# A change to a kernel

A Trainium2 kernel in raw Bass. Each change is traced through the code before it is run; then its result is given, and at the end why.

## The inputs

From the reference program:

~~~python
kernel_name = 'mk_metaformer_d1_conv_nhwc768_r4_6bacf0'
_drawn_inputs = setup_inputs
def setup_inputs(seed: int=0):
    np.random.seed(seed)
    _w = jnp.asarray
    def _rec_inputs():
        import jax
        import jax.numpy as jnp
        _gk = jax.random.key(seed)
        x = -0.0005963 + 1.001 * jax.random.normal(jax.random.fold_in(_gk, 1), (4, 32, 32, 192), jnp.float32)
        return x
    x = _rec_inputs()
    def _L0_conv_setup():
        import jax, jax.numpy as jnp
        import numpy as np
        B, H, W, DIM, HEADS = (4, 32, 32, 192, 12)
        HD = DIM // HEADS
        key = jax.random.key(seed)
        ks = jax.random.split(key, 5)
        return {'x': jax.random.normal(ks[0], (B, H, W, DIM), jnp.float32), 'qkv_w': jax.random.normal(ks[1], (3 * DIM, DIM), jnp.float32) * 0.02, 'qkv_b': jnp.zeros((3 * DIM,), jnp.float32), 'proj_w': jax.random.normal(ks[2], (DIM, DIM), jnp.float32) * 0.02, 'proj_b': jnp.zeros((DIM,), jnp.float32), 'rel_pos_h': jax.random.normal(ks[3], (2 * H - 1, HD), jnp.float32) * 0.02, 'rel_pos_w': jax.random.normal(ks[4], (2 * W - 1, HD), jnp.float32) * 0.02}
    _L0_conv_all = _L0_conv_setup()
    _L0_conv_in = {k: v for k, v in _L0_conv_all.items() if k in ('qkv_w', 'qkv_b', 'proj_w', 'proj_b', 'rel_pos_h', 'rel_pos_w')}
    del _L0_conv_all
    def _L0_ffn_setup():
        import jax, jax.numpy as jnp
        import numpy as np
        NUM_EXPERT = 8
        TOP_K = 1
        key = jax.random.key(seed)
        ks = jax.random.split(key, 6)
        B, S, D, E, F = (8, 512, 192, 8, 469)
        scale = 0.02
        return {'x': jax.random.normal(ks[0], (B, S, D), dtype=jnp.float32), 'Wg': jax.random.normal(ks[1], (E, D), dtype=jnp.float32) * scale, 'bg': jnp.zeros((E,), dtype=jnp.float32), 'W1': jax.random.normal(ks[2], (E, F, D), dtype=jnp.float32) * scale, 'W2': jax.random.normal(ks[3], (E, F, D), dtype=jnp.float32) * scale, 'W3': jax.random.normal(ks[4], (E, D, F), dtype=jnp.float32) * scale}
    _L0_ffn_all = _L0_ffn_setup()
    _L0_ffn_in = {k: v for k, v in _L0_ffn_all.items() if k in ('Wg', 'bg', 'W1', 'W2', 'W3')}
    del _L0_ffn_all
    return {'x': x, 'L0_conv_qkv_w': _L0_conv_in['qkv_w'], 'L0_conv_qkv_b': _L0_conv_in['qkv_b'], 'L0_conv_proj_w': _L0_conv_in['proj_w'], 'L0_conv_proj_b': _L0_conv_in['proj_b'], 'L0_conv_rel_pos_h': _L0_conv_in['rel_pos_h'], 'L0_conv_rel_pos_w': _L0_conv_in['rel_pos_w'], 'L0_ffn_Wg': _L0_ffn_in['Wg'], 'L0_ffn_bg': _L0_ffn_in['bg'], 'L0_ffn_W1': _L0_ffn_in['W1'], 'L0_ffn_W2': _L0_ffn_in['W2'], 'L0_ffn_W3': _L0_ffn_in['W3']}
def setup_inputs(seed=0):
    import zlib
    import numpy as np
    out = dict(_drawn_inputs(seed))
    spreads = {'L0_conv_qkv_b': (0.0, 0.326), 'L0_conv_proj_b': (0.0, 0.1), 'L0_ffn_bg': (0.0, 0.79)}
    factors = {'L0_conv_qkv_w': 8.0,
     'L0_conv_rel_pos_h': 8.0,
     'L0_conv_rel_pos_w': 8.0,
     'L0_ffn_Wg': 3.602,
     'L0_ffn_W1': 3.376,
     'L0_ffn_W2': 3.343,
     'L0_ffn_W3': 3.348}
    for name, (base, spread) in spreads.items():
        noise = np.random.default_rng([zlib.crc32(name.encode()), seed]).standard_normal(out[name].shape)
        drawn = base * np.exp(spread * noise) if base else spread * noise
        out[name] = jnp.asarray(drawn.astype(out[name].dtype))
    for name, factor in factors.items():
        out[name] = (out[name] * factor).astype(out[name].dtype)
    return out
~~~

## The kernel

This version passes the check below. Parts that the changes do not touch are left out, as marked.

~~~python
from contextlib import ExitStack
import concourse.bass as bass
from concourse import mybir
F32 = mybir.dt.float32
F16 = mybir.dt.float16
I32 = mybir.dt.int32
U32 = mybir.dt.uint32
ALU = mybir.AluOpType
ACT = mybir.ActivationFunctionType
AX = mybir.AxisListType.X
P = 128
B, H, W, D = 4, 32, 32, 192
HEADS, HD = 12, 16
N = H * W
T = B * N
TT = T // P
C = D // 2
BH = B * HEADS
HALF = 512
STEPS = T // HALF
# ... lines 21 to 27 stand in the diff
    pass
class Step:
    def __init__(self, n, group, slot, total, known):
        self.n, self.group, self.slot, self.total, self.known = n, group, slot, total, known
    def before(self, k):
        return not self.known or self.n >= k
    def after(self, k):
        return not self.known or self.n + k < self.total
def steps(engine, total, unroll, body):
    groups = total // unroll
    for j in range(unroll):
        body(Step(j, 0, j, total, True))
    if groups > 2:
        with engine.Fori(1, groups - 1) as g:
            for j in range(unroll):
                body(Step(unroll * g + j, g, j, total, False))
    for n in range(max(unroll, unroll * (groups - 1)), total):
        body(Step(n, n // unroll, n % unroll, total, True))
RUN = 4
# ... lines 47 to 51 left out
def project(nc, g):
    R = 2 * H - 1
    GROUPS = 3
# ... lines 55 to 58 left out
    RING, PER = 4, 4
    QS, QN = H // PER, N // PER
    with ExitStack() as ctx:
        sb = lambda name, shape, dt=F32: ctx.enter_context(nc.sbuf_tensor(name, shape, dt))
        sem = lambda name: ctx.enter_context(nc.semaphore(name))
# ... lines 64 to 67 left out
        ones = sb("ones_rows", [P, HALF], F16)
        stats = sb("stats", [P, TT, 6])
# ... lines 70 to 77 stand in the diff
        rel_tiles = g.weights[:, 0:2 * B * N].bitcast(F16).rearrange("p (t b n) -> p t b n", t=4, b=B)
# ... lines 79 to 92 stand in the diff
        qk_ready, hi_done, lo_done = sem("qk_ready"), sem("hi_done"), sem("lo_done")
        v_ready, v_copied = sem("v_ready"), sem("v_copied")
# ... lines 95 to 177 left out
        def _(pool):
            nc.gpsimd.memset(ones[:], 1.0).then_inc(ones_set, 1)
# ... lines 180 to 186 stand in the diff
                    pool.wait_ge(xt_ps_ready, 2 * n - 2)
                for i in range(TPS):
                    t = n * TPS + i
                    nc.gpsimd.tensor_scalar(xn[:, n % 2, i, :], g.x_sb[:, t, :], rstd[:, t:t + 1], shift[:, t:t + 1],
                                            ALU.mult, ALU.add).then_inc(xn_next, 1)
# ... lines 192 to 276 left out
        def _(act):
# ... lines 278 to 315 left out
            for n in range(STEPS):
# ... lines 317 to 319 left out
                high_products(n, 1)
# ... lines 321 to 331 stand in the diff
                if n == 1:
# ... lines 333 to 419 left out
    for at, src in ((0, k_hi), (K_LO, k_lo), (LOWER, k_hi)):
# ... lines 421 to 423 left out
        for at, src in ((0, (q_hi, q_lo)[i]), (LOWER, (q_lo, q_hi)[i])):
            sp.dma_start(q[at:at + HD, 2 * i:2 * i + 2, :], copies(src, 2)).then_inc(inc, 16)
def load_positions(sp, g, head, slot):
    q, inc = g.q_side[slot], g.loaded[slot]
    for i in range(2):
        quarters = slice(2 * i, 2 * i + 2)
        for part in range(2):
            at = LOWER if part != i else 0
# ... lines 432 to 437 stand in the diff
ROWS = MAX_ROW + 1
LOADS = 16
def attention(nc, g):
    SLOTS = B
    QUARTERS = 4
    QN = N // QUARTERS
    PAIR_TILES = KT // 2
# ... lines 445 to 451 stand in the diff
        sb = lambda name, shape, dt=F32: ctx.enter_context(nc.sbuf_tensor(name, shape, dt))
        sem = lambda name: ctx.enter_context(nc.semaphore(name))
        q_side, k_side, loaded, consts_loaded = g.q_side, g.k_side, g.loaded, g.att_consts_loaded
        values = [sb(f"values{j}", [P, KT, 2 * HD]) for j in range(SLOTS)]
        probs = sb("probs", [P, RING, HALF])
        neg_max = sb("neg_max", [P, 2, KT], F16)
# ... lines 458 to 487 stand in the diff
            return s.group + (s.slot + ahead) // SLOTS
        block = ctx.enter_context(nc.Block())
        @block.sync
        def _(sp):
# ... lines 492 to 499 left out
            for part in range(2):
                for j in range(2):
                    sp.wait_ge(g.rel_stored[part][j], 16 * (HEADS // 4))
            def step(s):
                if s.after(3):
# ... lines 505 to 520 stand in the diff
                    pool.wait_ge(max_t_ready, n - 1)
                pool.sem_inc(turn, 1)
                copies = neg_max[:, j % 2, :].rearrange("p (o t) -> p o t", o=1).broadcast_to([P, QUARTERS, KT])
                nc.gpsimd.tensor_copy(max_copies[:, j % 2, :, :], copies).then_inc(max_repeated, 1)
            repeat_max(0, 0, False)
# ... lines 526 to 534 stand in the diff
                instruction.then_inc(split, 1)
                pool.wait_ge(split, done[0])
# ... lines 537 to 557 left out
            consts += [(w[0][:], src[0:C, :]), (w[1][0:C, :], src[C:D, :]), (w[1][C:C + 1, :], g.proj_b)]
# ... lines 559 to 581 stand in the diff
                    c = n - TAILS_FROM - LEAD
# ... lines 583 to 595 left out
        def _(pe):
# ... lines 597 to 607 left out
            def bank_free(s, at):
                at, back = at - BANKS, 0
                while True:
                    if at < 0:
                        at, back = at + TURN, 1
                        if not s.before(1):
# ... lines 614 to 623 stand in the diff
                pe.wait_ge(max_repeated, n + 1)
                nc.tensor.matmul(max_t_ps, max_copies[:, j % 2, :, :].rearrange("p q t -> p (q t)"), ident16[:],
                                 start=True, stop=True).then_inc(max_t_ready, 1)
            def scores(s, u, i):
                k, tile = GROUP * u + i, 2 * u + i // 2
                bank_free(s, turn_of(k))
                queries = q_side[slot(s)][:, tile // 2, (i % 2) * HALF:(i % 2 + 1) * HALF]
                for at in range(0, P, COLS):
                    last = nc.tensor.matmul(ring_ps[turn_of(k) % BANKS][at:at + COLS, :], k_side[slot(s)][:, tile * P + at:tile * P + at + COLS],
                                            queries, start=True, stop=True, skip_group_check=True, tile_position=(0, at))
                last.then_inc(scores_ready, 1)
            def weighted_values(n, j, u):
                pe.wait_ge(exp_done, 2 * KT * n + GROUP * u + GROUP)
                for i in range(2):
                    tile = 2 * u + i
                    for quarter in range(QUARTERS):
                        queries = slice(quarter % 2 * QN, (quarter % 2 + 1) * QN)
                        last = nc.tensor.matmul(out_ps[quarter * 2 * HD:(quarter + 1) * 2 * HD, :], values[j][:, tile, :],
                                                probs[:, u % 2 * GROUP + 2 * i + quarter // 2, queries],
# ... lines 643 to 656 stand in the diff
                    raw_scores(n, n, t, KT * n + t >= 2)
                if n == 0:
                    transpose_max(0, 0)
            def step(s):
                for u in range(PAIR_TILES):
# ... lines 662 to 674 left out
                    if u == 0 and s.before(1):
                        weighted_values(s.n - 1, slot(s, -1), PAIR_TILES - 1)
# ... lines 677 to 695 stand in the diff
            def copy_max(n, j, fills):
                act.wait_ge(max_t_ready, n + 1)
# ... lines 698 to 708 stand in the diff
                    for i in range(GROUP):
                        k = GROUP * u + i
                        if i == 0 and (s.before(1) or u >= 2):
                            act.wait_ge(group_done, PAIR_TILES * s.n + u - 1)
# ... lines 713 to 723 stand in the diff
                dve.wait_ge(raw_ready, KT * n + t + 1)
# ... lines 725 to 740 stand in the diff
            def step(s):
                for u in range(PAIR_TILES):
                    for i in range(2):
                        if u == 0 and s.after(1):
# ... lines 745 to 754 stand in the diff
CHUNKS = [(c * FC, min(FC, F - c * FC)) for c in range(-(-F // FC))]
W3 = len(CHUNKS) * D
FFN_TILES = T // FT + EXPERTS - 1
# ... lines 758 to 764 left out
S = 3
R = 2 * S
def gate(nc, g):
    LAG = 3
    ROOTS = ((0, 2), (2, 4), (4, 6), (6, 7), (7, 8))
    BANKS, SLOTS = 3, 3
# ... lines 771 to 773 left out
    with ExitStack() as ctx:
# ... lines 775 to 781 stand in the diff
        mean, shift = sb("mean2", [P, TT]), sb("shift2", [P, TT])
        var, rstd, tmp = sb("var2", [P, TT]), sb("rstd2", [P, TT]), sb("tmp2", [P, TT])
        tn = sb("tn", [P, SLOTS, TPS, D])
# ... lines 785 to 796 stand in the diff
        tn_hi_done, tn_lo_done, tails_doubled = sem("tn_hi_done"), sem("tn_lo_done"), sem("tails_doubled")
        x1_stored, tn_stored = sem("x1_stored"), [sem(f"tn_stored{j}") for j in range(SLOTS)]
# ... lines 799 to 801 left out
        def wait_normalized(engine, s):
            if s < STEPS - 1:
                engine.wait_ge(tn_ready, s + 1)
            else:
                engine.wait_ge(last_ready, TPS)
# ... lines 807 to 812 stand in the diff
                sp.dma_start(g.token_tiles[:, tiles, AT_X:ROW], g.x_sb[:, tiles, :]).then_inc(x1_stored, 16)
            def store_normalized(s):
                sp.wait_ge(tails_doubled, s + 1)
                sp.dma_start(g.token_tiles[:, TPS * s:TPS * (s + 1), 0:AT_X],
                             parts[:, s % SLOTS].rearrange("p t q d -> p t (q d)").bitcast(F32)).then_inc(tn_stored[s % SLOTS], 16)
# ... lines 818 to 823 stand in the diff
            for j in range(SLOTS):
                sp.wait_ge(tn_stored[j], 16 * len(range(j, STEPS, SLOTS)))
            sp.wait_ge(experts_loaded, 16 * (EXPERTS // 2))
        @block.gpsimd
# ... lines 828 to 833 stand in the diff
                    pool.wait_ge(tn_hi_done, s - SLOTS + 1)
                    pool.wait_ge(tn_lo_done, s - SLOTS + 1)
                for i in range(TPS):
                    t = TPS * s + i
                    last = nc.gpsimd.tensor_scalar(tn[:, s % SLOTS, i, :], g.x_sb[:, t, :], rstd[:, t:t + 1], shift[:, t:t + 1], ALU.mult, ALU.add)
                last.then_inc(tn_ready, 1)
# ... lines 840 to 843 left out
            for b in range(2, STEPS + LAG + 1):
                if b >= LAG + 1:
# ... lines 846 to 870 stand in the diff
                pe.wait_ge(tails_doubled, s + 1)
# ... lines 872 to 879 left out
            def gates(s):
                pe.wait_ge(tt_ready, 2 * s + 2)
                for i in range(TPS):
# ... lines 883 to 886 left out
                    nc.tensor.matmul(high, top_lo, w16[0][:, 0:EXPERTS], start=False, stop=False, skip_group_check=True)
# ... lines 888 to 898 stand in the diff
                    turn_normalized(b - LAG - 1)
                if b == LAG + 2:
                    pe.wait_ge(gate_split, 6)
                if b >= LAG + 2:
# ... lines 903 to 916 stand in the diff
                tiles = slice(TPS * first, TPS * last)
                nc.scalar.activation(rstd[:, tiles], var[:, tiles], ACT.Sqrt).then_inc(root_done, 1)
            def copy_normalized(s):
                for c in range(2):
# ... lines 921 to 923 left out
                    nc.scalar.activation(tt[c][:, s % 2, :], tt_ps[c][:], ACT.Copy).then_inc(tt_ready, 1)
            def split_high(s):
                wait_normalized(act, s)
                if s >= SLOTS:
# ... lines 928 to 937 stand in the diff
                    split_high(b - LAG)
                if b >= LAG + 1:
# ... lines 940 to 947 stand in the diff
            nc.vector.tensor_copy(w16[1][:, EXPERTS:], g.gate_w[1][:]).then_inc(gate_split, 1)
            dve.wait_ge(gate_split, 3)
            nc.vector.tensor_tensor(w16[0][:, EXPERTS:], g.gate_w[0][:], w16[0][:, 0:EXPERTS], ALU.subtract).then_inc(gate_split, 1)
            nc.vector.tensor_tensor(w16[1][TAIL:P, 0:EXPERTS], g.gate_w[1][TAIL:P, :], w16[1][TAIL:P, EXPERTS:], ALU.subtract).then_inc(gate_split, 1)
# ... lines 952 to 967 left out
            def take_root(r):
                first, last = ROOTS[r]
                dve.wait_ge(stats_done, TPS * last)
                inverse_root(nc, dve, stats, mean, var, rstd, shift, tmp, EPS_FFN, chain, root, root_done, shift_done,
                             tiles=slice(TPS * first, TPS * last), calls=r)
            for b in range(STEPS + LAG + 1):
                if LAG + 1 <= b < STEPS:
# ... lines 975 to 980 stand in the diff
                    split_low(b - LAG)
# ... lines 982 to 1002 left out
def inverse_root(nc, dve, stats, mean, var, rstd, shift, tmp, eps, chain, root, root_done, shift_done, tiles=slice(0, TT), calls=0):
# ... lines 1004 to 1026 left out
def route(nc, g):
    E = EXPERTS
    FULL = T // FT
    LT = 8
    with ExitStack() as ctx:
        sb = lambda name, shape, dt=F32: ctx.enter_context(nc.sbuf_tensor(name, shape, dt))
        sem = lambda name: ctx.enter_context(nc.semaphore(name))
# ... lines 1034 to 1036 left out
        over, tiles, ends, before = sb("over", [P, E, FULL]), sb("tiles", [P, E]), sb("ends", [P, E]), sb("before_", [P, E])
        passed, experts_f, slot_f, slot = sb("passed", [P, FFN_TILES, E]), sb("experts_f", [P, FFN_TILES]), sb("slot_f", [P, TT]), sb("slot", [P, TT], I32)
# ... lines 1039 to 1045 left out
        group_ready, group_scaled, placed, found_ready = sem("group_ready"), sem("group_scaled"), sem("placed"), sem("found_ready")
# ... lines 1047 to 1114 left out
def experts(nc, g):
    with ExitStack() as ctx:
        sb = lambda name, shape, dt=F32: ctx.enter_context(nc.sbuf_tensor(name, shape, dt))
        sem = lambda name: ctx.enter_context(nc.semaphore(name))
# ... lines 1119 to 1128 left out
        psum = lambda name, shape, dt=F32: ctx.enter_context(nc.psum_tensor(name, shape, dt))
# ... lines 1130 to 1138 left out
        turn = sem("turn")
# ... lines 1140 to 1195 left out
            def step(s):
                j = s.slot % S
                pe.wait_ge(top_taken, s.n + 1)
                pe.wait_ge(tail_taken, s.n + 1)
                pe.wait_ge(t_copied, s.n + 1)
                if s.before(S):
                    pe.wait_ge(hid_done, s.n - S + 1)
                hidden(j, 0)
                if s.after(1):
                    transposes(s.n + 1, s.group + (s.slot + 1) // R, (s.slot + 1) % R, True)
                hidden(j, 1)
                if s.before(1):
                    output(s.n - 1, (j - 1) % S, s.before(2))
# ... lines 1209 to 1218 left out
            def step(s):
                act.wait_ge(h_ready, 2 * s.n + 1)
                if s.before(S):
                    act.wait_ge(hid_done, s.n - S + 1)
                j = s.slot % S
                nc.scalar.activation(act_sb[:, j].rearrange("p k t -> p (k t)"), h_ps[j][0][:], ACT.Silu).then_inc(silu_done, 1)
                if s.after(1):
                    copy_t(s.n + 1, (j + 1) % S, s.before(2))
                act.wait_ge(hid_done, s.n + 1)
                if s.before(S):
                    act.wait_ge(y_ready, s.n - S + 1)
                nc.scalar.activation(hid_hi[:, j].rearrange("p k t -> p (k t)"), hid[:, j].rearrange("p k t -> p (k t)"), ACT.Copy).then_inc(hid_hi_done, 1)
# ... lines 1231 to 1251 left out
            def step(s):
                j, two = s.slot % S, (s.slot + 2) % S
                if s.after(2):
                    e = expert_of(s.n + 2)
                dve.wait_ge(silu_done, s.n + 1)
                dve.wait_ge(h_ready, 2 * s.n + 2)
                if s.before(S):
                    dve.wait_ge(y_ready, s.n - S + 1)
                nc.vector.tensor_tensor(hid[:, j].rearrange("p k t -> p (k t)"), h_ps[j][1][:],
                                        act_sb[:, j].rearrange("p k t -> p (k t)"), ALU.mult).then_inc(hid_done, 1)
                if s.after(2):
                    take_hidden(e, two)
                dve.wait_ge(hid_hi_done, s.n + 1)
                flat = lambda t: t[:, j].rearrange("p k t -> p (k t)")
                nc.vector.tensor_tensor(flat(hid_lo), flat(hid), flat(hid_hi), ALU.subtract).then_inc(hid_lo_done, 1)
                if s.before(1):
                    back = (s.slot - 1) % R
                    add_residual(s.n - 1, back, (s.group - (s.slot == 0)) if s.before(R + 1) else None)
                if s.after(2) and s.before(1):
                    take_output(e, two)
# ... lines 1272 to 1284 left out
    for c, (at, size) in enumerate(CHUNKS):
        rows[:, 0:size, c] = w3[:, at:at + size]
    return rows.reshape(EXPERTS, P, chunks * D)
def constants():
    import numpy as np
    f = np.float32
    E = EXPERTS
# ... lines 1292 to 1307 left out
def build(nc, ins, out):
# ... lines 1309 to 1314 left out
    g.w1_t, g.w2_t, g.w3_rows = ins["w1_t"], ins["w2_t"], ins["w3_rows"]
    g.out_rows = out
    g.qk_split = nc.dram_tensor("qk_split", [2, 2, B * D, N], F16, kind="Internal").ap()
# ... lines 1318 to 1329 stand in the diff
        g.ident16 = sb("ident16", [P, P], F16)
# ... lines 1331 to 1333 left out
        g.gate_loaded, g.w3_stored = (ctx.enter_context(nc.semaphore(name)) for name in ("gate_loaded", "w3_stored"))
        TOPS = (2 * EXPERTS + 1) * FP
        g.weights = sb("expert_weights", [P, TOPS + EXPERTS * FP])
        g.w_top = g.weights[:, 0:2 * EXPERTS * FP].bitcast(F16).rearrange("p (c q f) -> p c q f", q=2, f=FP)
# ... lines 1338 to 1344 stand in the diff
            g.att_consts_loaded = attention_ctx.enter_context(nc.semaphore("att_consts_loaded"))
            g.rel_stored = [[attention_ctx.enter_context(nc.semaphore(f"rel_{part}_stored{j}")) for j in range(2)] for part in ("hi", "lo")]
            project(nc, g)
            attention(nc, g)
        sb = lambda name, shape, dt=F32: ctx.enter_context(nc.sbuf_tensor(name, shape, dt))
# ... lines 1350 to 1359 left out
    turned = lambda a: np.ascontiguousarray(np.swapaxes(np.asarray(a), -1, -2))
# ... lines 1361 to 1377 left out
~~~

## The check

Each version is built for the chip and then run in the instruction-level simulator with its race detector on. The run must end, and the outputs must be finite and agree with the reference within bounds. A version can fail by a data race, a semaphore race, a deadlock, NaN or inf, wrong values, a read of memory that it has not written, or a refusal by the build. The simulator fills memory that was never written with NaN and refuses most reads of bytes that still belong to an earlier tile.

## Change 1, to the kernel above

~~~diff
--- before.py
+++ after.py
@@ -21,7 +21,6 @@
 TPS = HALF // P
 HS = H // 2
 KT = N // P
-VW = HD + 1
 SCALE = HD ** -0.5
 EPS_ATT, EPS_FFN = 1e-6, 1e-5
 class Shared:
@@ -70,8 +69,8 @@
         mean, shift = sb("mean", [P, TT]), sb("shift", [P, TT])
         var, rstd, tmp = sb("var", [P, TT]), sb("rstd", [P, TT]), sb("tmp", [P, TT])
         warm = sb("warm", [P, 1])
-        xn = sb("xn", [P, 2, TPS, D])
-        xt = [sb("xt_hi_top", [P, 2, HALF], F16), sb("xt_lo_top", [P, 2, HALF], F16), sb("xt_tail", [P, 2, HALF], F16)]
+        xn = g.att_t[:, 1, T // 2:T // 2 + 2 * TPS * D].rearrange("p (s t d) -> p s t d", s=2, t=TPS)
+        xt = [tile[:].rearrange("p s n -> p (s n)").bitcast(F16).rearrange("p (s n) -> p s n", s=2) for tile in (g.out_t, g.spread, g.scaled)]
         table, table_hi, table_lo = sb("table", [P, 2 * R]), sb("table_hi", [P, 2 * R], F16), sb("table_lo", [P, 2 * R])
         head_mask = sb("head_mask", [P, GH])
         t_hi, t_lo = sb("table_blocks_hi", [P, 2, R, GH], F16), sb("table_blocks_lo", [P, 2, R, GH], F16)
@@ -79,14 +78,14 @@
         k_tiles = g.weights[:, 2 * B * N:2 * B * N + 4 * HALF].bitcast(F16)
         k_hi, k_lo = (k_tiles[:, 4 * HALF * part:4 * HALF * (part + 1)].rearrange("p (s m n) -> p s m n", s=2, m=2) for part in range(2))
         rel = [[rel_tiles[:, 2 * part + j] for j in range(2)] for part in range(2)]
-        stack = g.att_sb[:].rearrange("p t d -> p (t d)").bitcast(F16).rearrange("p (g n) -> p g n", g=GROUPS)
+        stack = g.att_t[:].rearrange("p c n -> p (c n)").bitcast(F16)[:, 0:GROUPS * T].rearrange("p (g n) -> p g n", g=GROUPS)
         ps = ctx.enter_context(nc.psum_tensor("project_ps", [P, 8, HALF], F32))
         T_PS, QK_PS, V_PS = 0, 2, 5
         x_loaded = [sem(f"x_loaded{c}") for c in range(len(X_CHUNKS))]
         w_loaded, bias_loaded, ident_loaded, table_loaded = sem("w_loaded"), sem("bias_loaded"), sem("ident_loaded"), sem("table_loaded")
         stats_done, chain, root, root_done = sem("stats_done"), sem("att_chain"), sem("att_root"), sem("att_root_done")
         warm_set, shift_done, w_hi_done, w_split = sem("warm_set"), sem("shift_done"), sem("w_hi_done"), sem("w_split")
-        bias_cleared, bias_hi_done, bias_split, v_sb_ones = sem("bias_cleared"), sem("bias_hi_done"), sem("bias_split"), sem("v_sb_ones")
+        bias_cleared, bias_hi_done, bias_split = sem("bias_cleared"), sem("bias_hi_done"), sem("bias_split")
         ones_set, k_scaled = sem("ones_set"), sem("k_scaled")
         table_chain, blocks_ready = sem("table_chain"), sem("blocks_ready")
         xn_first, xn_next, xt_ps_ready, xt_hi_ready, xt_lo_ready = sem("xn_first"), sem("xn_next"), sem("xt_ps_ready"), sem("xt_hi_ready"), sem("xt_lo_ready")
@@ -180,7 +179,6 @@
             nc.gpsimd.memset(bias16[:], 0.0).then_inc(bias_cleared, 1)
             pool.wait_ge(ones_set, 1)
             pool.wait_ge(bias_cleared, 1)
-            nc.gpsimd.memset(g.v_sb[:], 1.0).then_inc(v_sb_ones, 1)
             def normalize(n):
                 pool.wait_ge(shift_done, 2 if n < 4 else 3)
                 if n >= 2:
@@ -321,11 +319,9 @@
                 high_products(n, 2)
                 if n == 0:
                     high_tokens(1)
-                if n == 0:
-                    act.wait_ge(v_sb_ones, 1)
                 for i in range(2):
                     act.wait_ge(v_ready, 2 * n + i + 1)
-                    tiles = g.v_sb[:, n // 2 * HEADS:(n // 2 + 1) * HEADS, n % 2 * 4 + 2 * i:n % 2 * 4 + 2 * i + 2, 0:HD]
+                    tiles = g.v_sb[:, n // 2 * HEADS:(n // 2 + 1) * HEADS, n % 2 * 4 + 2 * i:n % 2 * 4 + 2 * i + 2, :]
                     nc.scalar.activation(tiles.rearrange("p h t d -> p t h d"),
                                          ps[:, V_PS + i, 0:2 * D].rearrange("p (t h d) -> p t h d", t=2, h=HEADS),
                                          ACT.Copy).then_inc(v_copied, 1)
@@ -432,6 +428,37 @@
             rows, cols = (g.rel_split[axis, part, :, head, slot, :].rearrange("(a r) n -> r a n", a=2) for axis in range(2))
             sp.dma_start(q[at + HD:at + HD + HS, quarters, :], rows[:, i:i + 1, :].broadcast_to([HS, 2, N])).then_inc(inc, 16)
             sp.dma_start(q[at + HD + HS:at + HD + 2 * HS, quarters, :], cols).then_inc(inc, 16)
+def store_sums(sp, g, n):
+    sp.wait_ge(g.out_copied, n + 1)
+    sp.dma_start(g.sums_dram[n % 2], g.out_t[HD::2 * HD, n % 2, :]).then_inc(g.sums_stored[n % 2], 16)
+def load_sums(sp, g, n):
+    sp.wait_ge(g.sums_stored[n % 2], 16 * (n // 2 + 1))
+    sp.dma_start(g.sums[:, n % 2, :], g.sums_dram[n % 2].rearrange("q n -> (q n)").rearrange("(p c) -> p c", p=P)).then_inc(g.sums_loaded[n % 2], 16)
+def invert_sums(nc, dve, g, slot, head, reused):
+    dve.wait_ge(g.sums_loaded[slot % 2], 16 * (B // 2 * head + slot // 2 + 1))
+    if reused:
+        dve.wait_ge(g.inverse_stored[slot % 2], 16 * (B // 2 * head + slot // 2))
+    nc.vector.reciprocal(g.inverse[:, slot % 2, :], g.sums[:, slot % 2, :]).then_inc(g.inverted, 1)
+def store_inverse(sp, g, n):
+    sp.wait_ge(g.inverted, n + 1)
+    sp.dma_start(g.inverse_dram[n % 2].rearrange("q n -> (q n)").rearrange("(p c) -> p c", p=P), g.inverse[:, n % 2, :]).then_inc(g.inverse_stored[n % 2], 16)
+def spread_inverse(sp, g, n):
+    sp.wait_ge(g.inverse_stored[n % 2], 16 * (n // 2 + 1))
+    for q in range(4):
+        sp.dma_start(g.spread[2 * HD * q:2 * HD * q + HD, n % 2, :],
+                     g.inverse_dram[n % 2, q:q + 1, :].broadcast_to([HD, N // 4])).then_inc(g.inverse_spread[n % 2], 16)
+def scale_output(nc, pool, g, n):
+    pool.wait_ge(g.inverse_spread[n % 2], 64 * (n // 2 + 1))
+    if n >= 2:
+        pool.wait_ge(g.placed[(n - 2) % B], 64 * ((n - 2) // B + 1))
+    nc.gpsimd.tensor_tensor(g.scaled[:, n % 2, :], g.out_t[:, n % 2, :], g.spread[:, n % 2, :], ALU.mult).then_inc(g.output_scaled, 1)
+def place_output(sp, g, n):
+    sp.wait_ge(g.output_scaled, n + 1)
+    head, image = n // B, n % B
+    at, c = head * HD % C, head * HD // C
+    for q in range(4):
+        queries = slice(image * N + q * N // 4, image * N + (q + 1) * N // 4)
+        sp.dma_start(g.att_t[at:at + HD, c, queries], g.scaled[2 * HD * q:2 * HD * q + HD, n % 2, :]).then_inc(g.placed[image], 16)
 K_LO = HD + 2 * HS
 LOWER = 64
 MAX_ROW = LOWER + HD + 2 * HS
@@ -445,7 +472,7 @@
     GROUP = 4
     RING = 2 * GROUP
     BANKS = 3
-    MAX_AT, TURNED_AT, TURN = 8, 13, 2 * KT + 2
+    MAX_AT, UNUSED_AT, TURN = 8, 17, 2 * KT + 2
     HIGH = HD + 2 * HS
     COLS = 2 * HD
     with ExitStack() as ctx:
@@ -458,30 +485,25 @@
         max_copies = sb("max_copies", [P, 2, QUARTERS, KT], F16)
         max_rows = sb("max_rows", [QUARTERS * KT, 2, P], F16)
         ident16 = g.ident16
-        out_t = sb("out_t", [P, QN])
-        recip = sb("recip", [P, KT])
         max_ps = [ctx.enter_context(nc.psum_tensor(f"max_ps{i}", [P, N], F32)) for i in range(2)]
         ring_ps = [ctx.enter_context(nc.psum_tensor(f"ring_ps{i}", [P, HALF], F32)) for i in range(BANKS)]
         out_ps = ctx.enter_context(nc.psum_tensor("out_ps", [P, QN], F32))
-        turned_ps = ring_ps[TURNED_AT % BANKS][:, 0:2 * QUARTERS * VW].rearrange("p (b q c) -> p b q c", b=2, q=QUARTERS)
         max_t_ps = ring_ps[MAX_AT % BANKS][0:QUARTERS * KT, 0:P]
-        zeroed = sem("values_zeroed")
+        values_ones = sem("values_ones")
         ident_cast = sem("ident_cast")
         max_loaded = [sem(f"max_loaded{j}") for j in range(SLOTS)]
         values_ready = sem("values_ready")
         raw_ready, tile_max = sem("raw_ready"), sem("tile_max")
         max_repeated, max_t_ready, max_copied = sem("max_repeated"), sem("max_t_ready"), sem("max_copied")
         scores_ready, exp_done, group_done = sem("scores_ready"), sem("exp_done"), sem("group_done")
-        out_copied, turned = sem("out_copied"), sem("out_turned")
-        recip_done, att_done, turn = sem("recip_done"), sem("att_done"), sem("max_turn")
+        turn = sem("max_turn")
         LEAD = 2
         tail_loaded, top_loaded = [sem(f"tail_loaded{j}") for j in range(LEAD)], [sem(f"top_loaded{j}") for j in range(LEAD)]
         split = sem("weights_split")
-        w3_whole, w3_parts = sb("w3_whole", [P, W3]), sb("w3_parts", [P, 2, W3], F16)
+        w3_whole, w3_parts = g.att_t[:, 1, 0:W3], g.att_t[:, 1, W3:2 * W3].bitcast(F16).rearrange("p (q f) -> p q f", q=2)
         w3_loaded = sem("w3_loaded")
         def turn_of(k):
-            at = k + (k >= MAX_AT)
-            return at + (at >= TURNED_AT)
+            return k + (k >= MAX_AT)
         def slot(s, ahead=0):
             return (s.slot + ahead) % SLOTS
         def head(s, ahead=0):
@@ -505,16 +527,29 @@
                     if s.before(1):
                         sp.wait_ge(scores_ready, 16 * s.n)
                     load_products(sp, g, head(s, 3), slot(s, 3))
+                if s.before(3):
+                    place_output(sp, g, s.n - 3)
+                if s.before(2):
+                    store_inverse(sp, g, s.n - 2)
+                if s.before(1):
+                    store_sums(sp, g, s.n - 1)
                 if s.after(1):
                     store_max(s.n + 1, slot(s, 1))
+                if s.before(2):
+                    spread_inverse(sp, g, s.n - 2)
+                if s.before(1):
+                    load_sums(sp, g, s.n - 1)
                 if s.after(3):
                     load_positions(sp, g, head(s, 3), slot(s, 3))
-            steps(sp, BH, SLOTS, step)
+            sp.wait_ge(g.spread_set, 1)
+            for n in range(BH):
+                step(Step(n, n // SLOTS, n % SLOTS, BH, True))
         @block.gpsimd
         def _(pool):
             for j in range(SLOTS):
-                nc.gpsimd.memset(values[j][:], 0.0).then_inc(zeroed, 1)
-            pool.wait_ge(zeroed, SLOTS)
+                nc.gpsimd.memset(values[j][:], 1.0).then_inc(values_ones, 1)
+            pool.wait_ge(values_ones, SLOTS)
+            nc.gpsimd.memset(g.spread[:], 1.0).then_inc(g.spread_set, 1)
             def repeat_max(n, j, reused):
                 pool.wait_ge(tile_max, KT * (n + 1))
                 if reused:
@@ -526,9 +561,11 @@
             def step(s):
                 if s.before(4):
                     pool.wait_ge(group_done, PAIR_TILES * (s.n - SLOTS + 1))
-                nc.gpsimd.tensor_copy(values[slot(s)][:, :, 0:VW], g.v_sb[:, head(s) + slot(s) * HEADS]).then_inc(values_ready, 1)
+                nc.gpsimd.tensor_copy(values[slot(s)][:, :, 0:HD], g.v_sb[:, head(s) + slot(s) * HEADS]).then_inc(values_ready, 1)
                 if s.after(1):
                     repeat_max(s.n + 1, slot(s, 1), s.before(1))
+                if s.before(2):
+                    scale_output(nc, pool, g, s.n - 2)
             done = [0]
             def split_step(instruction):
                 done[0] += 1
@@ -559,23 +596,30 @@
             w, src = g.gate_w, g.gate_wt
             consts += [(w[0][:], src[0:P, :]), (w[1][0:TAIL, :], src[P:D, :]), (w[1][TAIL:P, :], src[P:D, :]), (w[2][:], g.gate_b.broadcast_to([P, EXPERTS]))]
             CONSTS_FROM = BH - 2 - len(consts) // 2
-            W3_FROM, W3_EVERY = 3, 5
+            W3_FROM, W3_EVERY = 3, 2
+            W3_UNTIL = W3_FROM + W3_EVERY * EXPERTS
             def load_output(e):
-                pool.dma_start(w3_whole[:], g.w3_rows[e]).then_inc(w3_loaded, 16)
+                pool.dma_start(w3_whole, g.w3_rows[e]).then_inc(w3_loaded, 16)
             def split_output(e):
                 pool.wait_ge(w3_loaded, 16 * (e + 1))
                 if e:
                     pool.wait_ge(g.w3_stored, 16 * e)
-                split_step(nc.gpsimd.tensor_copy(w3_parts[:, 0], w3_whole[:]))
-                split_step(nc.gpsimd.tensor_tensor(w3_parts[:, 1], w3_whole[:], w3_parts[:, 0], ALU.subtract))
-                pool.dma_start(g.w3_split[e], w3_parts[:].rearrange("p q f -> p (q f)")).then_inc(g.w3_stored, 16)
+                split_step(nc.gpsimd.tensor_copy(w3_parts[:, 0], w3_whole))
+                split_step(nc.gpsimd.tensor_tensor(w3_parts[:, 1], w3_whole, w3_parts[:, 0], ALU.subtract))
+                pool.dma_start(g.w3_split[e], w3_parts.rearrange("p q f -> p (q f)")).then_inc(g.w3_stored, 16)
             for n in range(BH):
                 step(Step(n, n // SLOTS, n % SLOTS, BH, True))
                 e, phase = divmod(n - W3_FROM, W3_EVERY)
                 if 0 <= e < EXPERTS and phase == 0:
                     load_output(e)
-                if 0 <= e < EXPERTS and phase == 2:
+                if 0 <= e < EXPERTS and phase == 1:
                     split_output(e)
+                if n == W3_UNTIL:
+                    pool.wait_ge(g.w3_stored, 16 * EXPERTS)
+                    pool.wait_ge(max_repeated, n + 2)
+                    pool.wait_ge(g.output_scaled, n - 1)
+                    nc.gpsimd.memset(g.att_t[C:C + 1, 1, :], 1.0).then_inc(g.ones_row_set, 1)
+                    pool.wait_ge(g.ones_row_set, 1)
                 for dst, src in consts[2 * max(n - CONSTS_FROM, 0):2 * max(n + 1 - CONSTS_FROM, 0)]:
                     pool.dma_start(dst, src).then_inc(g.gate_loaded, 16)
                 if TAILS_FROM + LEAD <= n < TAILS_FROM + LEAD + 2 * EXPERTS:
@@ -614,10 +658,8 @@
                             return
                     if at == MAX_AT and (back or s.after(1)):
                         return pe.wait_ge(max_copied, s.n - back + 2)
-                    if at == TURNED_AT and s.before(1 + back):
-                        return pe.wait_ge(att_done, s.n - back)
-                    if at not in (MAX_AT, TURNED_AT):
-                        k = at - (at > MAX_AT) - (at > TURNED_AT)
+                    if at not in (MAX_AT, UNUSED_AT):
+                        k = at - (at > MAX_AT)
                         return pe.wait_ge(exp_done, 2 * KT * (s.n - back) + k + 1)
                     at -= BANKS
             def transpose_max(n, j):
@@ -643,14 +685,6 @@
                                                 start=(tile == 0), stop=(tile == KT - 1), skip_group_check=True,
                                                 tile_position=(0, quarter * 2 * HD))
                 last.then_inc(group_done, 1)
-            def turn_out(n):
-                pe.wait_ge(out_copied, n + 1)
-                picked = g.ident[:].rearrange("p (q c) -> p q c", q=QUARTERS)[:, :, 0:VW]
-                for b in range(2):
-                    for at in range(0, P, COLS):
-                        last = nc.tensor.matmul(turned_ps[at:at + COLS, b, :, :], out_t[:, b * P + at:b * P + at + COLS], picked,
-                                                start=True, stop=True, skip_group_check=True, tile_position=(0, at))
-                last.then_inc(turned, 1)
             for n, tiles in ((0, KT), (1, 6)):
                 pe.wait_ge(loaded[n], 16 * LOADS)
                 for t in range(tiles):
@@ -677,19 +711,14 @@
                     if u == 1:
                         pe.wait_ge(values_ready, s.n + 1)
                         if s.before(1):
-                            pe.wait_ge(out_copied, s.n)
+                            pe.wait_ge(g.out_copied, s.n)
                     if u >= 1:
                         weighted_values(s.n, slot(s), u - 1)
                     if u == 1 and s.after(1):
                         bank_free(s, MAX_AT)
                         transpose_max(s.n + 1, slot(s, 1))
-                    if u == 2 and s.before(1):
-                        bank_free(s, TURNED_AT)
-                        turn_out(s.n - 1)
             steps(pe, BH, SLOTS, step)
             weighted_values(BH - 1, (BH - 1) % SLOTS, PAIR_TILES - 1)
-            pe.wait_ge(exp_done, 2 * KT * BH)
-            turn_out(BH - 1)
         @block.scalar
         def _(act):
             nc.scalar.activation(ident16[:], g.ident[:], ACT.Copy).then_inc(ident_cast, 1)
@@ -698,11 +727,11 @@
                 if fills is not None:
                     act.wait_ge(max_loaded[(j - 2) % SLOTS], 16 * fills)
                 nc.scalar.activation(max_rows[:, j % 2, :], max_t_ps, ACT.Copy).then_inc(max_copied, 1)
-            def copy_out(n, reused):
+            def copy_out(n, j, reused):
                 act.wait_ge(group_done, PAIR_TILES * (n + 1))
                 if reused:
-                    act.wait_ge(turned, n)
-                nc.scalar.activation(out_t[:], out_ps[:], ACT.Copy).then_inc(out_copied, 1)
+                    act.wait_ge(g.output_scaled, n - 1)
+                nc.scalar.activation(g.out_t[:, j % 2, :], out_ps[:], ACT.Copy).then_inc(g.out_copied, 1)
             copy_max(0, 0, None)
             def step(s):
                 for u in range(PAIR_TILES):
@@ -713,11 +742,11 @@
                         act.wait_ge(scores_ready, 2 * KT * s.n + k + 1)
                         nc.scalar.activation(probs[:, u % 2 * GROUP + i, :], ring_ps[turn_of(k) % BANKS][:], ACT.Exp).then_inc(exp_done, 1)
                         if u == 0 and i == 3 and s.before(1):
-                            copy_out(s.n - 1, s.before(2))
+                            copy_out(s.n - 1, slot(s, -1), s.before(3))
                         if k + 1 == MAX_AT and s.after(1):
                             copy_max(s.n + 1, slot(s, 1), head(s, -1) + 1 if s.before(1) else None)
             steps(act, BH, SLOTS, step)
-            copy_out(BH - 1, True)
+            copy_out(BH - 1, (BH - 1) % SLOTS, True)
         @block.vector
         def _(dve):
             def take_max(n, j, t, reused):
@@ -725,16 +754,6 @@
                 if reused:
                     dve.wait_ge(max_repeated, n - 1)
                 nc.vector.tensor_reduce(neg_max[:, j % 2, t:t + 1], max_ps[t % 2][:], AX, ALU.max, negate=True).then_inc(tile_max, 1)
-            def normalize(n, at, j, reused):
-                dve.wait_ge(turned, n + 1)
-                by_tile = turned_ps.rearrange("p b q c -> p q b c")
-                if reused:
-                    dve.wait_ge(att_done, n)
-                nc.vector.reciprocal(recip[:].rearrange("p (q b) -> p q b", b=2), by_tile[:, :, :, HD]).then_inc(recip_done, 1)
-                dve.wait_ge(recip_done, n + 1)
-                dst = g.att_sb[:, j * KT:(j + 1) * KT, bass.ds(HD * at, HD)].rearrange("p (q b) d -> p q b d", b=2)
-                by = recip[:].rearrange("p (q b o) -> p q b o", b=2, o=1).broadcast_to([P, QUARTERS, 2, HD])
-                nc.vector.tensor_tensor(dst, by_tile[:, :, :, 0:HD], by, ALU.mult).then_inc(att_done, 1)
             for n, tiles in ((0, KT), (1, 6)):
                 for t in range(tiles):
                     take_max(n, n, t, False)
@@ -745,10 +764,9 @@
                             take_max(s.n + 1, slot(s, 1), 6 + i, False)
                         if u >= 1 and s.after(2):
                             take_max(s.n + 2, slot(s, 2), 2 * (u - 1) + i, u == 1 and i == 0)
-                    if u == 2 and s.before(1):
-                        normalize(s.n - 1, head(s, -1), slot(s, -1), s.before(2))
+                    if u == 0 and s.before(2):
+                        invert_sums(nc, dve, g, slot(s, -2), head(s, -2), s.before(4))
             steps(dve, BH, SLOTS, step)
-            normalize(BH - 1, HEADS - 1, B - 1, True)
 FT = 128
 EXPERTS, F = 8, 469
 FC = 118
@@ -775,7 +793,6 @@
         sb = lambda name, shape, dt=F32: ctx.enter_context(nc.sbuf_tensor(name, shape, dt))
         sem = lambda name: ctx.enter_context(nc.semaphore(name))
         w, wg = g.proj_w, g.gate_w
-        at = [sb("at_top", [C, 2, HALF]), sb("at_bottom", [C + 1, 2, HALF])]
         tt = [sb("tt_hi", [P, 2, 2 * HALF], F16), sb("tt_lo", [P, 2, 2 * HALF], F16)]
         w16 = [sb("gate_top_parts", [P, 2 * EXPERTS], F16), sb("gate_tail_parts", [P, 2 * EXPERTS], F16)]
         stats = sb("stats2", [P, TT, 6])
@@ -785,12 +802,11 @@
         parts = sb("tn_parts", [P, SLOTS, TPS, 2, ROW_PART], F16)
         warm = sb("warm2", [P, 1])
         psum = lambda name, shape: ctx.enter_context(nc.psum_tensor(name, shape, F32))
-        at_ps = [psum(f"at_ps{c}", [C, HALF]) for c in range(2)]
         tt_ps = [ctx.enter_context(nc.psum_tensor(f"tt_{part}_ps", [P, 2 * HALF], F16)) for part in ("hi", "lo")]
         p_ps = [psum(f"proj_ps{i}", [P, HALF]) for i in range(BANKS)]
         g_ps = psum("gate_ps", [P, TT * 2 * EXPERTS])
         experts_loaded, ones_set, rows_zeroed, warmed = sem("experts_loaded"), sem("gate_ones"), sem("rows_zeroed"), sem("warmed")
-        at_ps_ready, at_ready, proj_ready, x1_ready = sem("at_ps_ready"), sem("at_ready"), sem("proj_ready"), sem("x1_ready")
+        proj_ready, x1_ready = sem("proj_ready"), sem("x1_ready")
         stats_done, chain = sem("stats2_done"), sem("ffn_chain")
         root, root_done, shift_done, tn_ready = sem("root"), sem("root_done"), sem("shift2_done"), sem("tn_ready")
         last_ready = sem("last_tn_ready")
@@ -807,6 +823,13 @@
         @block.sync
         def _(sp):
             load_experts(sp, g, experts_loaded)
+            last, before = BH - 1, BH - 2
+            place_output(sp, g, before - 1)
+            store_inverse(sp, g, before)
+            store_sums(sp, g, last)
+            spread_inverse(sp, g, before)
+            load_sums(sp, g, last)
+            place_output(sp, g, before)
             def store_residual(s):
                 sp.wait_ge(x1_ready, 2 * s + 2)
                 tiles = slice(TPS * s, TPS * (s + 1))
@@ -818,6 +841,11 @@
             for b in range(STEPS + LAG + 1):
                 if b < STEPS:
                     store_residual(b)
+                if b == 1:
+                    store_inverse(sp, g, last)
+                    spread_inverse(sp, g, last)
+                if b == 2:
+                    place_output(sp, g, last)
                 if b >= LAG + 1:
                     store_normalized(b - LAG - 1)
             sp.wait_ge(x1_stored, 16 * STEPS)
@@ -828,6 +856,7 @@
         def _(pool):
             nc.gpsimd.memset(g.slot_rows[:], 0.0).then_inc(rows_zeroed, 1)
             pool.wait_ge(rows_zeroed, 1)
+            scale_output(nc, pool, g, BH - 2)
             def normalize(s):
                 pool.wait_ge(shift_done, root_of(s) + 1)
                 if s >= SLOTS:
@@ -846,25 +875,20 @@
                     double_tails(b - LAG - 1)
                 if b - 2 < STEPS - 1:
                     normalize(b - 2)
+                if b == 2:
+                    scale_output(nc, pool, g, BH - 1)
         @block.tensor
         def _(pe):
             pe.wait_ge(g.gate_loaded, CONSTS)
-            def turn_attention(s):
-                if s:
-                    pe.wait_ge(at_ready, 2 * s)
-                for c in range(2):
-                    for i in range(TPS):
-                        last = nc.tensor.transpose(at_ps[c][:, i * P:(i + 1) * P], g.att_sb[:, TPS * s + i, c * C:(c + 1) * C], g.ident[:])
-                    last.then_inc(at_ps_ready, 1)
             def project_out(s):
-                pe.wait_ge(at_ready, 2 * s + 2)
+                pe.wait_ge(g.placed[s // 2], 64 * HEADS)
                 for i in range(TPS):
                     n = 2 * s + i // 2
                     if i % 2 == 0 and n >= BANKS:
                         pe.wait_ge(x1_ready, n - BANKS + 1)
                     for c in range(2):
                         last = nc.tensor.matmul(p_ps[n % BANKS][:, i % 2 * D:(i % 2 + 1) * D],
-                                                at[c][:, s % 2, i * P:(i + 1) * P], w[c][:], start=(c == 0), stop=(c == 1))
+                                                g.att_t[0:C + c, c, (TPS * s + i) * P:(TPS * s + i + 1) * P], w[c][:], start=(c == 0), stop=(c == 1))
                     if i % 2:
                         last.then_inc(proj_ready, 1)
             def turn_normalized(s):
@@ -888,11 +912,8 @@
                     nc.tensor.matmul(high, tail_hi, w16[1][:, 0:EXPERTS], start=False, stop=False, skip_group_check=True)
                     last = nc.tensor.matmul(high, tail_lo, w16[1][:, EXPERTS:], start=False, stop=True, skip_group_check=True)
                 last.then_inc(gate_ready, 1)
-            turn_attention(0)
-            pe.wait_ge(ones_set, 1)
+            pe.wait_ge(g.ones_row_set, 1)
             for b in range(STEPS + LAG + 2):
-                if b + 1 < STEPS:
-                    turn_attention(b + 1)
                 if b < STEPS:
                     project_out(b)
                 if LAG + 1 <= b < STEPS + LAG + 1:
@@ -903,14 +924,8 @@
                     gates(b - LAG - 2)
         @block.scalar
         def _(act):
-            act.wait_ge(ones_set, 2)
+            act.wait_ge(ones_set, 1)
             nc.scalar.activation(warm[:], warm[:], ACT.Sqrt).then_inc(warmed, 1)
-            def copy_attention(s):
-                for c in range(2):
-                    act.wait_ge(at_ps_ready, 2 * s + c + 1)
-                    if s >= 2 and c == 0:
-                        act.wait_ge(proj_ready, 2 * s - 2)
-                    nc.scalar.activation(at[c][0:C, s % 2, :], at_ps[c][:], ACT.Copy).then_inc(at_ready, 1)
             def take_root(r):
                 first, last = ROOTS[r]
                 act.wait_ge(root, 2 * r + 1)
@@ -928,10 +943,7 @@
                     act.wait_ge(tn_stored[s % SLOTS], 16 * (s // SLOTS))
                     act.wait_ge(tt_ps_ready, 2 * (s - SLOTS) + 2)
                 nc.scalar.activation(parts[:, s % SLOTS, :, 0, 0:D], tn[:, s % SLOTS], ACT.Copy).then_inc(tn_hi_done, 1)
-            copy_attention(0)
             for b in range(STEPS + LAG + 1):
-                if b + 1 < STEPS:
-                    copy_attention(b + 1)
                 if b - 1 in ended:
                     take_root(ended[b - 1])
                 if LAG <= b < STEPS + LAG:
@@ -940,8 +952,8 @@
                     copy_normalized(b - LAG - 1)
         @block.vector
         def _(dve):
-            nc.vector.memset(at[1][C:C + 1, :, :], 1.0).then_inc(ones_set, 1)
             nc.vector.memset(warm[:], 1.0).then_inc(ones_set, 1)
+            invert_sums(nc, dve, g, B - 2, HEADS - 1, True)
             dve.wait_ge(g.gate_loaded, CONSTS)
             nc.vector.tensor_copy(w16[0][:, 0:EXPERTS], g.gate_w[0][:]).then_inc(gate_split, 1)
             nc.vector.tensor_copy(w16[1][0:TAIL, 0:EXPERTS], g.gate_w[1][0:TAIL, :]).then_inc(gate_split, 1)
@@ -975,6 +987,8 @@
                     split_low(b - LAG - 1)
                 if b < STEPS:
                     residual(b)
+                if b == 1:
+                    invert_sums(nc, dve, g, B - 1, HEADS - 1, True)
                 if b in ended:
                     take_root(ended[b])
                 if b == STEPS - 1:
@@ -1318,12 +1332,21 @@
     g.rel_split = nc.dram_tensor("rel_split", [2, 2, H, HEADS, B, N], F16, kind="Internal").ap()
     g.w3_split = nc.dram_tensor("w3_split", [EXPERTS, P, 2 * W3], F16, kind="Internal").ap()
     g.token_rows = nc.dram_tensor("token_rows", [T, ROW], F32, kind="Internal").ap()
+    g.sums_dram, g.inverse_dram = (nc.dram_tensor(name, [2, 4, N // 4], F32, kind="Internal").ap() for name in ("sums_dram", "inverse_dram"))
     g.token_tiles = g.token_rows.rearrange("(t p) d -> p t d", p=P)
     with ExitStack() as ctx:
         sb = lambda name, shape, dt=F32: ctx.enter_context(nc.sbuf_tensor(name, shape, dt))
         g.ident = sb("ident_sb", [P, P])
         g.x_sb = sb("x_sb", [P, TT, D])
-        g.att_sb = sb("att_sb", [P, TT, D])
+        g.att_t = sb("att_t", [P, 2, T])
+        g.out_t, g.spread, g.scaled = (sb(name, [P, 2, N // 4]) for name in ("out_t", "spread", "scaled"))
+        g.sums, g.inverse = (sb(name, [P, 2, N // P]) for name in ("sums", "inverse"))
+        sem = lambda name: ctx.enter_context(nc.semaphore(name))
+        g.out_copied, g.inverted, g.output_scaled = sem("out_copied"), sem("inverted"), sem("output_scaled")
+        g.spread_set, g.ones_row_set = sem("spread_set"), sem("ones_row_set")
+        g.sums_stored, g.sums_loaded, g.inverse_stored, g.inverse_spread = (
+            [sem(f"{name}{j}") for j in range(2)] for name in ("sums_stored", "sums_loaded", "inverse_stored", "inverse_spread"))
+        g.placed = [sem(f"placed{j}") for j in range(B)]
         g.gates = sb("gates_sb", [P, TT, EXPERTS])
         g.tile_expert = sb("tile_expert", [P, FFN_TILES], I32)
         g.slot_token = sb("slot_token", [P, FFN_TILES], U32)
@@ -1338,7 +1361,7 @@
         g.w_tail = g.weights[:, TOPS:].bitcast(F16).rearrange("p (c f) -> p c f", f=FP)
         with ExitStack() as attention_ctx:
             sb = lambda name, shape, dt=F32: attention_ctx.enter_context(nc.sbuf_tensor(name, shape, dt))
-            g.v_sb = sb("v_sb", [P, BH, KT, VW])
+            g.v_sb = sb("v_sb", [P, BH, KT, HD])
             g.q_side = [sb(f"q_side{j}", [ROWS, 4, N], F16) for j in range(B)]
             g.k_side = [sb(f"k_side{j}", [ROWS, N], F16) for j in range(B)]
             g.loaded = [attention_ctx.enter_context(nc.semaphore(f"loaded{j}")) for j in range(B)]
~~~

### Trace

**Step 1. Hunks in order.**
- `VW` goes.
- Project: `xn` becomes a view of `g.att_t`, `xt` views of `g.out_t`, `g.spread` and `g.scaled`; `stack` moves to `att_t`. The ones memset of `v_sb` and its semaphore go.
- - New helpers `store_sums` to `place_output`, with two-slot buffers.
- Attention: slot 17 of the ring is unused; `w3_whole` and `w3_parts` are views of `att_t`; `turn_out` and `normalize` go; `values` is filled with ones; SP is unrolled.
- Pool: `scale_output`, a faster W3 schedule and a ones row.
- Gate: the attention transposes go; `project_out` reads `att_t`; the last two heads' tails move in.
- Build: new persistent tiles and semaphores; `v_sb` narrows.

**Step 2. Do the project views collide?** `att_t` has 2·4096 = 8192 fp32 per partition. `stack` takes 3·4096 F16, which is fp32 0..6143. `xn` starts at 4096+2048 = 6144 and takes 2·4·192 = 1536, ending at 7680. Each `xt` source is 2·256 fp32 = 1024 F16 = 2·512. Disjoint, and the shapes match.

**Step 3. W3 in `att_t`.** W3 = 4·192 = 768. `w3_whole` is columns 0..767 of half 1; the parts are 768 fp32 = 1536 F16 at 768..1535. `place_output` first writes half 1 at head 6, n = 24, after `output_scaled` 25, which pool issues at step 26. Pool at n = 19 already did `pool.wait_ge(g.w3_stored, 16 * EXPERTS)`. The last split is e = 7 at 3+14+1 = 18, so 128 is reachable. The same block waits `max_repeated` 21 (`repeat_max(20)` was issued at step 19) and `output_scaled` 18 (`scale_output(17)`, also step 19): both counts exist. The ones row is partition 96; placed rows end at 95.

**Step 4. Output layout.** `values` holds V in 0:16 and ones in 16:32, so `out_ps` rows 32q..32q+15 are outputs and 32q+16.. are sums. `out_t[HD::2 * HD]` is partitions 16, 48, 80, 112, stepped in dim 0, in a DMA. The Trainium skill's DMA page warns against whole-partition steps in later dims, which does not occur here. Query q·256+col goes to `image*N + q*N//4`, and head 6 gives at = 0, c = 1. Channel order agrees with `proj_w` split at 96.

**Step 5. Is spread or scaled read unwritten?** `scale_output` reads 128 partitions, while the spread DMAs write 64 of them. `memset(g.spread[:], 1.0)` writes the rest, and SP waits `spread_set` before any spread DMA. Pool later waits 64 on `inverse_spread`, so its own memset is ordered through SP.

**Step 6. Reuse of the two-slot buffers, n against n-2.**
- `sums_dram` and `sums`: `load_sums(n-2)` is read before `invert_sums(n-2)`; SP's `store_inverse(n-2)` at step n waits `inverted`, and `store_sums(n)` and `load_sums(n)` come at step n+1.
- `inverse`: `invert_sums` waits 16·(n//2) on `inverse_stored`, the store of n-2. For n = 2 that is 16; for n = 46 it is 16·23.
- `inverse_dram` and `spread`: `place_output(n-2)` at step n+1 waits `output_scaled` n-1, which follows the spread and the read; the overwrites are at step n+2.
- `scaled`: pool waits `placed` of n-2.
- `out_t`: `copy_out(n)` waits `output_scaled` n-1, for n ≥ 2, as `s.before(3)` with s = n+1 gives.

Two DMAs are never trusted to finish in issue order here.

**Step 7. Semaphore counts.** `placed[image]` gets 64 per head, and the next place on that image is four steps later, after earlier waits. `inverse_spread` 64·(n//2+1) covers all four DMAs, and no later set is issued before it is consumed. No partial count can satisfy a wait.

**Step 8. Ring banks.** `turn_of(15)` = 16, TURN = 18, a multiple of 3. Position 2 goes back to 17, skipped, then 14 with k = 13, and waits 16·(n-1)+14 of `exp_done`. Position 11 goes to 8 and waits `max_copied`. The removed wait on `att_done` in `bank_free` guarded only the removed user of bank 1. `out_ps` is still guarded by `g.out_copied`.

**Step 9. Can the longer chain deadlock?** At SP step s: `place_output(s-3)` needs pool step s-1; `store_inverse(s-2)` needs DVE step s at u = 0, after `take_max(s+1, 7)`, which needs PE step s at u = 0; that in turn needs the max of s, stored at SP step s-1. `store_sums(s-1)` needs ACT step s at u = 0, whose `copy_out(s-1)` needs `scale_output(s-3)`, pool step s-1, fed by SP step s-1. Pool's `repeat_max(s)` there needs DVE step s-1, and `store_max(s)` needs ACT step s-1. Every edge goes to an earlier step or an earlier point. Loading s+3 comes late on SP but is needed only by PE at step s+1. No cycle. The hidden first lines of SP are unchanged.

**Step 10. The tail across blocks.** Attention's SP ends with place 44, inverse 45, sums 46. Gate does place 45, inverse 46, sums 47, spread 46, load 47, place 46. DVE inverts slot 2 of head 11 = 46 before its other waits; pool scales 46 first. For 47: DVE at b = 1, SP stores and spreads at b = 1, pool scales at b = 2 after `normalize(0)`, whose root ends at b = 1. PE needs image 3 only at s = 6, and SP's b = 2 needs `x1_ready` 6 and pool's scale of 47. Finite, with no loop. The tiles and semaphores that live across the blocks are in the outer context.

**Step 11. Gate operands.** `project_out` reads 96 and 97 partitions, all placed, plus the ones row after `g.ones_row_set`. It waits 64·12 on `placed[s // 2]`, the image that it reads. `ones_set` now counts one memset, and ACT waits 1.

**Step 12. Space.** Per partition the persistent tiles grow by 8192+6144+128 = 14464 bytes. Attention gives back 1536 (`v_sb`), 1056 and 6144, so it grows by 5728; gate gives back 8192; project gives back 12288 and `v_sb`'s 1536, so it grows by 640. The printed attention tiles stand near 200 KB against about 208 KiB, but some of the persistent tiles are left out, so the total cannot be formed. This stays the main uncertainty.

**Step 13. Engine rules.** Pool's multiply has SBUF operands only; ACT evacuates PSUM; the reciprocal is on [128, 8] in SBUF. Legal.

**Step 14. Weighing.** No fault follows from the printed lines. The riskiest new access is the placement into half 1 of `att_t` over the W3 staging, closed by `pool.wait_ge(g.w3_stored, 16 * EXPERTS)` before `scale_output(24)`. A refusal for space is the remaining risk. The forecast is a pass.

Verdict before the run: it passes the check (chance of passing: 77 in 100).

### Result

The version passed the check. It also gave the right result on a Trainium2 chip.

## Why change 1 passed

A near version failed with a data race:

~~~text
RaceCondition: Serialization hazard (Pool instruction with Q7 core 6 writing SBUF partitions 96-111 then Pool instruction with Q7 core 0 writing SBUF partitions 96-111): the earlier instruction is Pool instruction #193 and engine Pool is only synchronized with Pool instructions through #189 when the current instruction issues; two Q7 cores both reading, or both writing, the same 16 SBUF partitions at the same time can corrupt data and hang the Pool engine (seen on trn2 hardware). Make the Pool engine wait for the earlier instruction's completion before it issues the current one.
Earlier instruction:
[cut]
~~~

From that version to this one (the hunks that bear on the fault; 14 others are left out):

~~~diff
--- before.py
+++ after.py
@@ -544,4 +565,6 @@
                 if s.after(1):
                     repeat_max(s.n + 1, slot(s, 1), s.before(1))
+                if s.before(2):
+                    scale_output(nc, pool, g, s.n - 2)
             done = [0]
             def split_step(instruction):
@@ -594,5 +617,8 @@
                 if n == W3_UNTIL:
                     pool.wait_ge(g.w3_stored, 16 * EXPERTS)
+                    pool.wait_ge(max_repeated, n + 2)
+                    pool.wait_ge(g.output_scaled, n - 1)
                     nc.gpsimd.memset(g.att_t[C:C + 1, 1, :], 1.0).then_inc(g.ones_row_set, 1)
+                    pool.wait_ge(g.ones_row_set, 1)
                 for dst, src in consts[2 * max(n - CONSTS_FROM, 0):2 * max(n + 1 - CONSTS_FROM, 0)]:
                     pool.dma_start(dst, src).then_inc(g.gate_loaded, 16)
~~~

The place that could most easily break is the one-partition memset `nc.gpsimd.memset(g.att_t[C:C + 1, 1, :], 1.0)`. It starts at partition 96, so Q7 core 0 serves it, while Pool instructions that start at partition 0 serve 96-111 with core 6. Pool program order does not order the two cores; the GPSIMD skill page says consecutive Pool instructions are not a barrier, and the message adds that two cores writing the same 16 partitions can corrupt data and hang the engine.

The near version waited only `pool.wait_ge(g.w3_stored, 16 * EXPERTS)` there. The message reports #193, a core 6 write, against a core 0 write of 96-111, with Pool synchronized only through #189. Likely #193 is the copy into `max_copies` in `repeat_max(20)`, issued at n = 19; the message names no tensors.

This version adds `pool.wait_ge(max_repeated, n + 2)`, which is 21, the completion of that copy. `pool.wait_ge(g.output_scaled, n - 1)`, which is 18, covers `scale_output(17)`, new on Pool. `pool.wait_ge(g.ones_row_set, 1)` holds the later partition-0 Pool work behind the memset. What happens with any one of the three removed is not run.

The trace in hindsight. The pass was reached, but not by the deciding hazard: step 3 counted `max_repeated` 21 and `output_scaled` 18 correctly, yet used them only to show that the waits can be met. It did not ask which Q7 core serves partition 96, and left out `pool.wait_ge(g.ones_row_set, 1)`. Step 14 named the W3 staging as the riskiest access, which is sound but is not where the near version broke.

Step 12's "near 200 KB" rested on left-out sizes such as `FP`; the build's acceptance settles the space doubt. Steps 9 and 10, which leaned in part on unprinted lines, are settled for deadlock by the simulator and by the run on the chip.

To carry over. When a Pool instruction starting at a nonzero partition is added beside Pool instructions starting at 0, map each to its Q7 cores from its own start partition, and look for completion waits on both sides where different cores touch the same 16 partitions.
